# A change to a kernel

A Trainium2 kernel in raw Bass. Each change is traced through the code before it is run; then its result is given, and at the end why.

## The inputs

From the reference program:

~~~python
kernel_name = 'mk_gnn_preln_d2_gnn_r8_4f386d'
_drawn_inputs = setup_inputs
def setup_inputs(seed: int=0):
    np.random.seed(seed)
    _w = jnp.asarray
    def _rec_inputs():
        import jax
        import jax.numpy as jnp
        _gk = jax.random.key(seed)
        x = -0.0005121 + 1.001 * jax.random.normal(jax.random.fold_in(_gk, 1), (12500, 32), jnp.float32)
        src = jax.random.randint(jax.random.fold_in(_gk, 2), (400000,), 0, 12500, jnp.int32)
        dst = jax.random.randint(jax.random.fold_in(_gk, 3), (400000,), 0, 12500, jnp.int32)
        _o = jnp.argsort(dst, stable=True)
        src = src[_o]
        dst = dst[_o]
        edge_attr_32 = -9.77346e-05 + 0.999888 * jax.random.normal(jax.random.fold_in(_gk, 12), (400000, 32), jnp.float32)
        node_vec1 = jax.random.uniform(jax.random.fold_in(_gk, 13), (12500, 1), jnp.float32, 0.0, 0.999991)
        node_vec1_n2 = jax.random.uniform(jax.random.fold_in(_gk, 14), (12500, 1), jnp.float32, 0.0, 0.999991)
        return (x, src, dst, edge_attr_32, node_vec1, node_vec1_n2)
    x, src, dst, edge_attr_32, node_vec1, node_vec1_n2 = _rec_inputs()
    def _L0_gnn_setup():
        import jax, jax.numpy as jnp
        import numpy as np
        N_NODES = 12500
        N_EDGES = 200000
        D_FEAT = 32
        key = jax.random.key(seed)
        k1, k2, k3, k4, k5 = jax.random.split(key, 5)
        src_feats = jax.random.normal(k1, (N_NODES, D_FEAT), dtype=jnp.float32)
        cj = jax.random.uniform(k2, (N_NODES, 1), dtype=jnp.float32)
        ci = jax.random.uniform(k3, (N_NODES, 1), dtype=jnp.float32)
        src_idx = jax.random.randint(k4, (N_EDGES,), 0, N_NODES, dtype=jnp.int32)
        dst_idx = jax.random.randint(k5, (N_EDGES,), 0, N_NODES, dtype=jnp.int32)
        return {'src_feats': src_feats, 'cj': cj, 'ci': ci, 'src_idx': src_idx, 'dst_idx': dst_idx}
    _L0_gnn_all = _L0_gnn_setup()
    _L0_gnn_in = {k: v for k, v in _L0_gnn_all.items() if k in ()}
    del _L0_gnn_all
    def _L1_gnn_setup():
        import jax, jax.numpy as jnp
        import numpy as np
        N_NODES = 6250
        N_EDGES = 200000
        D_FEAT = 32
        key = jax.random.key(seed)
        k1, k2, k3, k4 = jax.random.split(key, 4)
        node_feat = jax.random.normal(k1, (N_NODES, D_FEAT), dtype=jnp.float32)
        edge_feat = jax.random.normal(k2, (N_EDGES, D_FEAT), dtype=jnp.float32)
        eps = jnp.zeros((1,), dtype=jnp.float32)
        src = jax.random.randint(k3, (N_EDGES,), 0, N_NODES, dtype=jnp.int64)
        dst = jax.random.randint(k4, (N_EDGES,), 0, N_NODES, dtype=jnp.int64)
        return {'node_feat': node_feat, 'edge_feat': edge_feat, 'eps': eps, 'src': src, 'dst': dst}
    _L1_gnn_all = _L1_gnn_setup()
    _L1_gnn_in = {k: v for k, v in _L1_gnn_all.items() if k in ('eps',)}
    del _L1_gnn_all
    return {'x': x, 'src': src, 'dst': dst, 'edge_attr_32': edge_attr_32, 'node_vec1': node_vec1, 'node_vec1_n2': node_vec1_n2, 'L1_gnn_eps': _L1_gnn_in['eps']}
def setup_inputs(seed=0):
    import zlib
    import numpy as np
    out = dict(_drawn_inputs(seed))
    spreads = {}
    factors = {}
    for name, (base, spread) in spreads.items():
        noise = np.random.default_rng([zlib.crc32(name.encode()), seed]).standard_normal(out[name].shape)
        drawn = base * np.exp(spread * noise) if base else spread * noise
        out[name] = jnp.asarray(drawn.astype(out[name].dtype))
    for name, factor in factors.items():
        out[name] = (out[name] * factor).astype(out[name].dtype)
    return out
~~~

## The kernel

This version passes the check below. Parts that the changes do not touch are left out, as marked.

~~~python
import concourse.bass as bass
from concourse import mybir
from contextlib import ExitStack
F32 = mybir.dt.float32
I32 = mybir.dt.int32
F16 = mybir.dt.float16
BF16 = mybir.dt.bfloat16
ALU = mybir.AluOpType
ACT = mybir.ActivationFunctionType
AX = mybir.AxisListType.X
LN_EPS = 1e-5
def gnn_two_layers(nc, x, src, dst, edge_attr, node_vec1, node_vec1_n2, eps, out):
    N, F = x.shape
    E = src.shape[0]
    P = 128
    J = 25
    UNITS = E // (P * J)
    SORTED = 3
    BATCHES = -(-UNITS // SORTED)
    LAST = UNITS - (BATCHES - 1) * SORTED
    PADDED = BATCHES * SORTED
    assert E == UNITS * P * J and UNITS <= P and BATCHES % 2 == 0
    ROUNDS = (BATCHES - 6) // 2
    SE = SORTED * J
    NP = 125
    C = N // NP
    CHUNKS = 4
    CC = C // CHUNKS
    assert N == NP * C and C == CHUNKS * CC
    BUCKETS = C // 2
    TILES = 2 * BUCKETS
    CAP = 2 * P
    SLOTS = TILES * P
    GROUP = 10
    HALF = GROUP // 2
    GROUPS = TILES // GROUP
    assert TILES == GROUPS * GROUP and GROUPS % 2 == 0 and GROUP % 2 == 0
    S = 3
    WIDE = S * F
    WS = 128
    WA = 320
    WT = 224
    UP = WA - WT
    Q = P // F
    QN = (P // Q) * C
    KQ = QN // WS
    assert Q * QN >= N and QN == KQ * WS
    ACC = QN + WA
    FARS = Q * KQ
    ROW = F + 1
    LAYERS = 2
    HELPED = CHUNKS - 1
    TO_INTEGER = 1.5 * 2.0 ** 23
    PAD = 10
    assert TILES % PAD == 0
    MESSAGES = 4
# ... lines 57 to 64 left out
    table0 = nc.dram_tensor("table0", (N, WIDE), BF16, kind="Internal").ap()
    table1 = nc.dram_tensor("table1", (N, F), F32, kind="Internal").ap()
    table0_v = table0.rearrange("(p c) f -> p c f", c=C)
    table1_v = table1.rearrange("(p c) f -> p c f", c=C)
    records = nc.dram_tensor("records", (BATCHES * SLOTS + 2 * SE * P, ROW), F32, kind="Internal").ap()
    records_b = records[0:BATCHES * SLOTS, :].rearrange("(b p t) w -> b p (t w)", p=P, t=TILES)
    ctx = ExitStack()
    with ctx:
        def sb(name, shape, dt=F32):
            return ctx.enter_context(nc.sbuf_tensor(name, shape, dt))
        def pb(name, shape, dt=F32):
            return ctx.enter_context(nc.psum_tensor(name, shape, dt))
        def sem(name):
            return ctx.enter_context(nc.semaphore(name))
        ident = sb("ident", [P, P])
        ident16 = sb("ident16", [P, P], F16)
        before = sb("before", [P, P], F16)
# ... lines 82 to 111 left out
        parts = sb("parts", [NP, C, WIDE], BF16)
# ... lines 113 to 135 left out
        second = sb("second", [P, SE])
        unhandled = sb("unhandled", [P, SE])
        outside = sb("outside", [P, SE])
        tile_rel = sb("tile_rel", [P, SE])
# ... lines 140 to 157 left out
        GE = GROUP * P
        SIZES = [2 * 2 * GE, 2 * GROUP * WA, MESSAGES * GROUP * WIDE, 2 * GE]
# ... lines 160 to 163 left out
        def dst_onehot(g, t):
            room = dst_room[:, g % 2, 0:WA] if t == 0 else dst_room[:, g % 2, WA + (t - 1) * WT:WA + t * WT]
            return room if g == 0 and t == 0 else room[:, 0:WT]
        sorted_message = arena[:, starts[2]:starts[2] + SIZES[2]].rearrange("p (k t w) -> p k t w", k=MESSAGES, t=GROUP)
        key_row = arena[0:NP, starts[3]:starts[3] + SIZES[3]].bitcast(F16).rearrange("p (k e) -> p k e", k=2)
        PIECE = CC * F
# ... lines 170 to 182 left out
        BANK = 512
# ... lines 184 to 190 left out
        far_spread = misc[:, WS:2 * WS]
        prefix = misc[:, 2 * WS:2 * WS + SORTED * BUCKETS]
        base_ps = candidates[1][:, 0:UNITS]
        most_ps = misc[0:1, 2 * WS:2 * WS + P]
        def per_layer(name):
            return [sem(f"{name}{l}") for l in range(LAYERS)]
        def per_half(name):
            return [sem(f"{name}_{h}") for h in range(2)]
        def per_layer_half(name):
            return [[sem(f"{name}{l}_{h}") for h in range(2)] for l in range(LAYERS)]
        x_loaded = [sem(f"x_loaded{k}") for k in range(CHUNKS)]
        small_loaded = sem("small_loaded")
# ... lines 203 to 208 left out
        record_loaded = per_layer_half("record_loaded")
        table_stored = per_layer("table_stored")
        scatters_begun = sem("scatters_begun")
        gathers_begun = sem("gathers_begun")
# ... lines 213 to 241 left out
        table_ready = sem("table_ready")
        part1_ready = sem("part1_ready")
        parts_ready = sem("parts_ready")
# ... lines 245 to 282 left out
        def chunk(k):
            return slice(k * CC, (k + 1) * CC)
        def per_node(t, k):
            return t[:, chunk(k)].unsqueeze(2).to_broadcast([NP, CC, F])
        def center(eng, k):
            return eng.tensor_tensor(centered[:, chunk(k), :], xs[:, chunk(k), :], per_node(mean, k), ALU.subtract)
        def add_product(eng, k):
            return eng.tensor_tensor(xs[:, chunk(k), :], xs[:, chunk(k), :], product[k], ALU.add)
        def is_first(b):
            return isinstance(b, int) and b == 0
        def left_after(b):
            return BATCHES - 1 - b if isinstance(b, int) else 2
        def over_batches(eng, body):
            for b in range(2):
                body(b, b, 1)
            with eng.Fori(0, ROUNDS) as r:
                body(r * 2 + 2, 0, r + 2)
                body(r * 2 + 3, 1, r + 2)
            for b in range(2 + 2 * ROUNDS, BATCHES):
                body(b, b % 2, b // 2 + 1)
        def ahead(l, b, h, u, g):
            if 0 <= g < GROUPS:
                return b, h, u, g
            if g >= GROUPS and l == 1 and left_after(b) > 0:
                return b + 1, 1 - h, u + h, g - GROUPS
            return None
        def over_groups(l, b, step):
            for g in range(-3 if l == 0 else -6 if is_first(b) else 0, GROUPS):
                step(g)
        def at_least(eng, semaphore, value):
            if not isinstance(value, int) or value > 0:
                eng.wait_ge(semaphore, value)
        def any_beyond(eng):
            eng.wait_ge(flag_ready, 1)
            return eng.value_load(any_far_i[0:1, 0:1], min_val=0, max_val=1)
        def is_last(b):
            return left_after(b) == 0
        def units_in(b):
            return LAST if is_last(b) else SORTED
        def all_units(b, u):
            return SORTED * (u - 1) + units_in(b)
        def batch_units(b):
            return bass.ds(b * SORTED, units_in(b))
        @block.sync
        def _(sp):
            def sp_at_least(semaphore, value):
                if not isinstance(value, int) or value > 0:
                    sp.wait_ge(semaphore, value)
                    sp.sem_inc(loads_begun, 1)
            def load_src_sorted(b, h):
                n = units_in(b)
                sp.dma_start(src_sorted[:, h, 0:n * J].rearrange("p (v j) -> p v j", j=J),
                             src_v[batch_units(b), :, :].rearrange("v p j -> p v j")).then_inc(src_sorted_loaded[h], 16)
            def load_stage(b, h):
                for v in range(units_in(b)):
                    sp.dma_start(stage[:, h, v * J:(v + 1) * J, 0:F],
                                 attr_v[bass.ds(b * SORTED + v, 1), :, :].rearrange("o p (j f) -> (o p) j f", f=F)).then_inc(stage_loaded[h], 16)
            def fill(b, h):
                sp.dma_start(records_b[bass.ds(b, 1), :, :].rearrange("o p (k n) -> (o p) k n", k=TILES // PAD),
                             pad[:].rearrange("p t w -> p (t w)").unsqueeze(1).to_broadcast([P, TILES // PAD, PAD * ROW])).then_inc(padded[h], 16)
            def load_record(l, b, h):
                sp.dma_start(record[:, h, :, :].rearrange("p t w -> p (t w)"),
                             records_b[bass.ds(b, 1), :, :].rearrange("o p n -> (o p) n")).then_inc(record_loaded[l][h], 16)
            load_src_sorted(0, 0)
            sp.dma_start(dst_first[:], dst.rearrange("(s n) -> s n", n=P * J)[:, 0:2]).then_inc(first_loaded, 16)
            sp.dma_start(dst_all[:, 0:SORTED, :], dst_pv[:, 0:SORTED, :]).then_inc(dst0_loaded, 16)
            load_stage(0, 0)
            sp_at_least(pad_ready, 2)
# ... lines 351 to 355 left out
            sp.dma_start(eps_in[:], eps.partition_broadcast(NP)).then_inc(small_loaded, 16)
            sp.dma_start(dst_all[:, SORTED:UNITS, :], dst_pv[:, SORTED:UNITS, :]).then_inc(dst_loaded, 16)
            load_src_sorted(1, 1)
            load_stage(1, 1)
            fill(1, 1)
            def step0(b, h, u):
                left = left_after(b)
                if left >= 2:
                    sp_at_least(scans_ready, b + 1)
                    load_src_sorted(b + 2, h)
                sp_at_least(scattered[h], 16 * J * all_units(b, u))
                sp_at_least(key_rows_ready[0], 2 * GROUPS * (b - 1))
                sp_at_least(dst_onehot_ready[0], GROUPS * (b - 1))
                load_record(0, b, h)
                if left >= 2:
                    load_stage(b + 2, h)
                    fill(b + 2, h)
            over_batches(sp, step0)
            def load_far(l, s):
                sp.dma_start(src_far[:], src_v[bass.ds(s, 1), :, :].rearrange("o p j -> (o p) j")).then_inc(far_loaded[l], 16)
                sp.dma_start(dst_far[:], dst_v[bass.ds(s, 1), :, :].rearrange("o p j -> (o p) j")).then_inc(far_loaded[l], 16)
                if l == 1:
                    sp.dma_start(attr.rearrange("p j f -> p (j f)"),
                                 attr_v[bass.ds(s, 1), :, :].rearrange("o p n -> (o p) n")).then_inc(far_loaded[l], 16)
            def far_loads(l):
                with sp.If(any_beyond(sp) > 0):
                    with sp.Fori(0, UNITS) as s:
                        sp_at_least(far_added[l], s * FARS + 1)
                        load_far(l, s)
                    sp_at_least(far_added[l], UNITS * FARS + 1)
# ... lines 386 to 392 left out
            def step1(b, h, u):
                left = left_after(b)
                if left >= 2:
                    sp_at_least(key_rows_ready[1], 2 * GROUPS * (b + 1))
                    sp_at_least(dst_onehot_ready[1], GROUPS * (b + 1))
                    sp_at_least(sum_ready, GROUPS * (b + 1))
                    load_record(1, b + 2, h)
# ... lines 400 to 402 left out
        def _(pool):
            pool.memset(zero[:], 0.0).then_inc(ln_eps_ready, 1)
            pool.memset(ln_eps[:], LN_EPS).then_inc(ln_eps_ready, 1)
            pool.memset(ident[:], 0.0).then_inc(pool_steps, 1)
            pool.memset(before[:], 0.5).then_inc(pool_steps, 1)
            pool.iota(bucket_iota[:], pattern=[[1, BUCKETS], [0, J]], base=0, channel_multiplier=0,
                      allow_small_or_imprecise_dtypes=True).then_inc(consts_ready, 1)
            pool.memset(not_first[:], 1.0).then_inc(pool_steps, 1)
            pool.wait_ge(pool_steps, 3)
            pool.affine_select(out=ident[:], in_=ident[:], compare_op=ALU.not_equal, fill=1.0, base=0,
                               pattern=[[-1, P]], channel_multiplier=1).then_inc(ident_ready, 1)
            pool.memset(not_first[:, :, 0:1], 0.0).then_inc(consts_ready, 1)
            pool.affine_select(out=before[:], in_=before[:], compare_op=ALU.is_ge, fill=-0.5, base=-1,
                               pattern=[[1, P]], channel_multiplier=-1).then_inc(consts_ready, 1)
            pool.memset(halves[:], 0.5).then_inc(consts_ready, 1)
            pool.memset(less_halves[:], -0.5).then_inc(consts_ready, 1)
            pool.iota(batch_start[:], pattern=[[SLOTS, BATCHES]], base=-TILES, channel_multiplier=0,
                      allow_small_or_imprecise_dtypes=True).then_inc(consts_ready, 1)
            pool.iota(trash[:], pattern=[[SE * P, 2], [P, SE]], base=BATCHES * SLOTS, channel_multiplier=1,
                      allow_small_or_imprecise_dtypes=True).then_inc(consts_ready, 1)
            pool.iota(window_iota[:], pattern=[[1, WA]], base=0, channel_multiplier=0,
                      allow_small_or_imprecise_dtypes=True).then_inc(consts_ready, 1)
            pool.iota(row_key[:], pattern=[[P, 2]], base=0, channel_multiplier=1,
                      allow_small_or_imprecise_dtypes=True).then_inc(consts_ready, 1)
            pool.iota(far_start[:], pattern=[[WS, FARS]], base=0, channel_multiplier=0,
                      allow_small_or_imprecise_dtypes=True).then_inc(consts_ready, 1)
            def scatter(b, h, u):
                pool.wait_ge(ranked, b + 1)
                pool.wait_ge(stage_loaded[h], 16 * all_units(b, u))
                pool.wait_ge(padded[h], 16 * u)
                pool.sem_inc(scatters_begun, 1)
                for e in range(units_in(b) * J):
                    pool.indirect_dma_start(
                        records, bass.IndirectOffsetOnAxis(ap=place_i[:, h, e:e + 1], axis=0),
                        stage[:, h, e, :], None).then_inc(scattered[h], 16)
            over_batches(pool, scatter)
            def far_gathers(l):
                with pool.If(any_beyond(pool) > 0):
                    pool.wait_ge(table_stored[l], 16 * CHUNKS)
                    with pool.Fori(0, UNITS) as s:
                        pool.wait_ge(far_loaded[l], (32 if l == 0 else 48) * (s + 1))
                        pool.sem_inc(gathers_begun, 1)
                        for j in range(J):
                            pool.indirect_dma_start(
                                message[:, j, :] if l == 0 else rows[:, j, :], None, table0 if l == 0 else table1,
                                bass.IndirectOffsetOnAxis(ap=src_far[:, j:j + 1], axis=0)).then_inc(far_gathered[l], 16)
            far_gathers(0)
            for k in range(HELPED):
                pool.wait_ge(product_ready, k + 1)
                add_product(pool, k).then_inc(x1_ready, 1)
                pool.wait_ge(mean_ready, k + 1)
                center(pool, k).then_inc(centered_ready, 1)
            far_gathers(1)
        @block.scalar
        def _(act):
            act.wait_ge(ln_eps_ready, 2)
            nc.scalar.activation(root_eps[:], ln_eps[:], ACT.Sqrt)
            def square(l, k):
                if l == 0 or k < HELPED:
                    act.wait_ge(centered_ready, l * CHUNKS + k + 1)
                else:
                    act.wait_ge(last_centered, 1)
                nc.scalar.activation(squares[k], centered[:, chunk(k), :], ACT.Square).then_inc(squares_ready, 1)
            def deviation(l, k):
                act.wait_ge(var_ready, l * CHUNKS + k + 1)
                nc.scalar.activation(std[:, chunk(k)], sumsq[:, chunk(k)], ACT.Sqrt, bias=ln_eps[0:NP, 0:1],
                                     scale=1.0 / F).then_inc(std_ready, 1)
            def table_part1(l, k):
                act.wait_ge(table_ready, l * CHUNKS + k + 1)
                nc.scalar.activation(parts[:, chunk(k), 0:F], centered[:, chunk(k), :], ACT.Copy).then_inc(part1_ready, 1)
            def store_table(l, k):
                if l == 0:
                    act.wait_ge(parts_ready, k + 1)
                    act.dma_start(table0_v[:, chunk(k), :], parts[:, chunk(k), :]).then_inc(table_stored[0], 16)
                else:
                    act.wait_ge(table_ready, CHUNKS + k + 1)
                    act.dma_start(table1_v[:, chunk(k), :], centered[:, chunk(k), :]).then_inc(table_stored[1], 16)
            def copy_prefix(b):
                act.wait_ge(prefix_ready, b + 1)
                nc.scalar.activation(prefix16[:, 0:units_in(b) * BUCKETS], prefix[:, 0:units_in(b) * BUCKETS], ACT.Copy).then_inc(prefix_copied, 1)
            def clear_acc(l):
                if l == 0:
                    act.wait_ge(keys_built, 2)
                else:
                    act.wait_ge(nodes_ready, CHUNKS)
                nc.scalar.activation(acc[:], zero[:, 0:1].to_broadcast([P, ACC]), ACT.Copy).then_inc(acc_zeroed, 1)
            for l in range(LAYERS):
                def node_rows():
                    for i in range(CHUNKS + 3):
                        if 0 <= i - 2 < CHUNKS:
                            deviation(l, i - 2)
                        if i < CHUNKS:
                            square(l, i)
                        if 0 <= i - 3 < CHUNKS:
                            if l == 1:
                                store_table(l, i - 3)
                            table_part1(l, i - 3)
# ... lines 500 to 502 left out
                def copy_keys(b, h, u, g):
                    nth = GROUPS * b + g
                    for k in range(2):
                        act.wait_ge(key_rows_ready[l], 2 * nth + k + 1)
                        if k == 0:
                            at_least(act, src_onehot_ready[l], 2 * nth - 2)
                        nc.scalar.activation(key_row[:, g % 2, k * HALF * P:(k + 1) * HALF * P],
                                             key_rows[k][0:NP, 0:HALF * P], ACT.Copy).then_inc(key_rows_copied[l], 1)
                def copy_candidates(b, h, u, g):
                    nth = GROUPS * b + g
                    at_least(act, sorted_done[l], nth - 3)
                    for k in range(2):
                        act.wait_ge(candidates_ready[l], 2 * nth + k + 1)
                        nc.scalar.activation(
                            sorted_message[:, (2 * h + g) % MESSAGES, k * HALF:(k + 1) * HALF, :],
                            candidates[k][:, 0:HALF * WIDE].rearrange("p (t w) -> p t w", t=HALF), ACT.Copy).then_inc(message_ready[l], 1)
                def first_part(b, h, u, g):
                    nth = GROUPS * b + g
                    at_least(act, sorted_done[l], nth - 3)
                    act.wait_ge(sum_ready, nth + 1)
                    nc.scalar.activation(sorted_message[:, (2 * h + g) % MESSAGES, :, 0:F], summed[:, (2 * h + g) % MESSAGES, :, :],
                                         ACT.Relu).then_inc(first_ready, 1)
                def second_part(b, h, u, g):
                    act.wait_ge(left_ready, GROUPS * b + g + 1)
                    nc.scalar.activation(sorted_message[:, (2 * h + g) % MESSAGES, :, F:2 * F], summed[:, (2 * h + g) % MESSAGES, :, :],
                                         ACT.Copy).then_inc(second_ready, 1)
                def copy_sorted(b, h):
                    act.wait_ge(sorted_done[l], GROUPS * (b + 1))
                    at_least(act, sorted_joined_ready[l], b)
                    nc.scalar.activation(sorted_sums[:], sorted_agg[h][0:WIDE, 0:WA], ACT.Copy).then_inc(sorted_copied[l], 1)
                if l == 0:
# ... lines 534 to 536 left out
                    clear_acc(0)
                else:
                    node_rows()
                    clear_acc(1)
                act.wait_ge(parts_ready, (l + 1) * CHUNKS)
                def step0(b, h, u):
                    if left_after(b) >= 2:
                        copy_prefix(b + 2)
                    def group(g):
                        if ahead(l, b, h, u, g + 3):
                            copy_keys(*ahead(l, b, h, u, g + 3))
                        if ahead(l, b, h, u, g + 2):
                            copy_candidates(*ahead(l, b, h, u, g + 2))
                    over_groups(l, b, group)
                    copy_sorted(b, h)
                def step1(b, h, u):
                    def group(g):
                        if ahead(l, b, h, u, g + 2):
                            second_part(*ahead(l, b, h, u, g + 2))
                        if ahead(l, b, h, u, g + 3):
                            first_part(*ahead(l, b, h, u, g + 3))
                        if g == 0 and not is_first(b):
                            copy_sorted(b - 1, 1 - h)
                        if ahead(l, b, h, u, g + 6):
                            copy_keys(*ahead(l, b, h, u, g + 6))
                    over_groups(l, b, group)
                over_batches(act, step0 if l == 0 else step1)
                if l == 1:
                    copy_sorted(BATCHES - 1, (BATCHES - 1) % 2)
                    with act.If(any_beyond(act) > 0):
                        with act.Fori(0, UNITS) as s:
                            act.wait_ge(far_sum, s + 1)
                            nc.scalar.activation(message[:, :, 0:F], attr, ACT.Relu).then_inc(far_first, 1)
                            act.wait_ge(far_left, s + 1)
                            nc.scalar.activation(message[:, :, F:2 * F], attr, ACT.Copy).then_inc(far_second, 1)
            for k in range(CHUNKS):
                act.wait_ge(result_ready, k + 1)
                act.dma_start(out_v[:, chunk(k), :], xs[:, chunk(k), :]).then_inc(out_stored, 16)
            act.wait_ge(out_stored, 16 * CHUNKS)
        @block.tensor
        def _(pe):
            pe.wait_ge(ident_ready, 1)
            pe.wait_ge(spread_ready, 1)
            nc.tensor.matmul(base_ps, spread[:], ident[0:UNITS, 0:UNITS], start=True, stop=True).then_inc(base_spread, 1)
            def prefixes(b):
                pe.wait_ge(scans_ready, b + 1)
                n = units_in(b)
                for v in range(n):
                    for w in range(n):
                        last = nc.tensor.matmul(prefix[:, v * BUCKETS:(v + 1) * BUCKETS],
                                                before[:] if w == v else halves[:] if w < v else less_halves[:],
                                                counts[:, w, J - 1:BUCKETS * J:J], start=(w == 0), stop=(w == n - 1))
                last.then_inc(prefix_ready, 1)
            pe.wait_ge(consts_ready, 5)
            prefixes(0)
            prefixes(1)
            pe.wait_ge(dve_consts, 4)
            for l in range(LAYERS):
                def turn_keys(b, h, u, g):
                    nth = GROUPS * b + g
                    if g == 0:
                        pe.wait_ge(record_loaded[l][h], 16 * u)
                    for k in range(2):
                        at_least(pe, key_rows_copied[l], 2 * nth - 1 + k if not (isinstance(nth, int) and nth == 0) else 0)
                        for t in range(HALF):
                            tile = g * GROUP + k * HALF + t
                            column = record16[:, h, tile, 2 * F:2 * F + 1].to_broadcast([P, NP])
                            last = nc.tensor.transpose(key_rows[k][0:NP, t * P:(t + 1) * P], column, ident16[:])
                        last.then_inc(key_rows_ready[l], 1)
                def pick(b, h, u, g):
                    nth = GROUPS * b + g
                    if isinstance(nth, int) and nth == 0:
                        pe.wait_ge(parts_ready, (l + 1) * CHUNKS)
                    pe.wait_ge(src_onehot_ready[l], 2 * nth + 2)
                    if l == 0:
                        for k in range(2):
                            at_least(pe, message_ready[l], 2 * nth - 1 + k if not (isinstance(nth, int) and nth == 0) else 0)
                            for t in range(HALF):
                                tile = k * HALF + t
                                bucket = (g * GROUP + tile) // 2
                                for o in range(2):
                                    last = nc.tensor.matmul(candidates[k][:, t * WIDE:(t + 1) * WIDE],
                                                            src_onehot[:, g % 2, o, tile * P:(tile + 1) * P],
                                                            parts[:, 2 * bucket + o, :], start=(o == 0), stop=(o == 1))
                            last.then_inc(candidates_ready[l], 1)
                    else:
                        at_least(pe, sum_ready, nth - 1)
                        for tile in range(GROUP):
                            bucket = (g * GROUP + tile) // 2
                            for n, (i, o) in enumerate([(i, o) for i in reversed(range(S)) for o in range(2)]):
                                last = nc.tensor.matmul(candidates[g % 2][:, tile * F:(tile + 1) * F],
                                                        src_onehot[:, g % 2, o, tile * P:(tile + 1) * P],
                                                        parts[:, 2 * bucket + o, i * F:(i + 1) * F],
                                                        start=(n == 0), stop=(n == 2 * S - 1))
                        last.then_inc(candidates_ready[l], 1)
                def products(b, h, u, g):
                    nth = GROUPS * b + g
                    agg = sorted_agg[h][0:WIDE, 0:WA]
                    if g == 0:
                        at_least(pe, sorted_copied[l], b - 1)
                    pe.wait_ge(dst_onehot_ready[l], nth + 1)
                    pe.wait_ge(message_ready[l], 2 * nth + 2 if l == 0 else nth + 1)
                    for t in range(GROUP):
                        into = agg if g == 0 and t == 0 else agg[:, UP * (t % 2):UP * (t % 2) + WT]
                        last = nc.tensor.matmul(into, sorted_message[:, (2 * h + g) % MESSAGES, t, :],
                                                dst_onehot(g, t), start=(g == 0 and t == 0),
                                                stop=(g == GROUPS - 1 and t == GROUP - 1))
                    last.then_inc(sorted_done[l], 1)
                def join_sorted(b):
                    pe.wait_ge(sorted_copied[l], b + 1)
                    if not is_first(b):
                        pe.wait_ge(acc_added[l], b)
                    nc.tensor.matmul(sorted_joined, join[:], sorted_sums[:], start=True, stop=True).then_inc(sorted_joined_ready[l], 1)
                def step0(b, h, u):
                    if left_after(b) >= 2:
                        prefixes(b + 2)
                    def group(g):
                        if ahead(l, b, h, u, g + 3):
                            turn_keys(*ahead(l, b, h, u, g + 3))
                        if g >= 0:
                            products(b, h, u, g)
                        if ahead(l, b, h, u, g + 2):
                            pick(*ahead(l, b, h, u, g + 2))
                    over_groups(l, b, group)
                    join_sorted(b)
                    if is_last(b):
                        pe.wait_ge(most_ready, 1)
                        nc.tensor.transpose(most_ps, most[:], ident[:]).then_inc(most_turned, 1)
                def step1(b, h, u):
                    def group(g):
                        if ahead(l, b, h, u, g + 6):
                            turn_keys(*ahead(l, b, h, u, g + 6))
                        if ahead(l, b, h, u, g + 4):
                            pick(*ahead(l, b, h, u, g + 4))
                        if g >= 0:
                            products(b, h, u, g)
                        if g == 1 and not is_first(b):
                            join_sorted(b - 1)
                    over_groups(l, b, group)
                over_batches(pe, step0 if l == 0 else step1)
                if l == 1:
                    join_sorted(BATCHES - 1)
                with pe.If(any_beyond(pe) > 0):
                    with pe.Fori(0, UNITS) as s:
                        with pe.Fori(0, FARS) as w:
                            if l == 0:
                                pe.wait_ge(far_gathered[l], 16 * J * (s + 1))
                            else:
                                pe.wait_ge(far_message, s + 1)
                            pe.wait_ge(far_onehot[l], s * FARS + w + 1)
# ... lines 687 to 696 left out
        def _(dve):
            steps = [0]
            def link(ins):
                steps[0] += 1
                ins.then_inc(dve_steps, 1)
                dve.wait_ge(dve_steps, steps[0])
            def mean_of(l, k):
                link(nc.vector.reduce_sum(sums[:, chunk(k)], xs[:, chunk(k), :], AX))
                last = nc.vector.tensor_scalar(mean[:, chunk(k)], sums[:, chunk(k)], 1.0 / F, None, ALU.mult)
                if l == 1 and k < HELPED:
                    last.then_inc(mean_ready, 1)
                else:
                    link(last)
                    center(nc.vector, k).then_inc(centered_ready if l == 0 else last_centered, 1)
            def sum_squares(l, k):
                dve.wait_ge(squares_ready, l * CHUNKS + k + 1)
                nc.vector.reduce_sum(sumsq[:, chunk(k)], squares[k], AX).then_inc(var_ready, 1)
            def table_rows(l, k):
                dve.wait_ge(std_ready, l * CHUNKS + k + 1)
                link(nc.vector.reciprocal(rstd[:, chunk(k)], std[:, chunk(k)]))
                if l == 0:
                    link(nc.vector.tensor_tensor(rstd[:, chunk(k)], rstd[:, chunk(k)], cj[:, chunk(k)], ALU.mult))
                nc.vector.scalar_tensor_tensor(centered[:, chunk(k), :], centered[:, chunk(k), :], 0.0,
                                               per_node(rstd, k), ALU.max, ALU.mult).then_inc(table_ready, 1)
            def table_parts(l, k):
                dve.wait_ge(part1_ready, l * CHUNKS + k + 1)
                part = [parts[:, chunk(k), i * F:(i + 1) * F] for i in range(S)]
                left = left_over[k % len(left_over)]
                link(nc.vector.tensor_tensor(left, centered[:, chunk(k), :], part[0], ALU.subtract))
                link(nc.vector.tensor_copy(part[1], left))
                nc.vector.tensor_tensor(part[2], left, part[1], ALU.subtract).then_inc(parts_ready, 1)
            def node_rows(l):
                for i in range(CHUNKS + 3):
                    if l == 0 and i == 0:
                        dve.wait_ge(small_loaded, 48)
                    if i < CHUNKS:
                        sum_squares(l, i)
                    if 0 <= i - 1 < CHUNKS:
                        table_rows(l, i - 1)
                    if 0 <= i - 2 < CHUNKS:
                        table_parts(l, i - 2)
            RANK1 = 8 + SORTED + 2 * SORTED - 1
            def rank_within(b, h, u):
                nth = [0]
                n = units_in(b)
                w = n * J
                def step(ins):
                    nth[0] += 1
                    ins.then_inc(rank1_steps, 1)
                    dve.wait_ge(rank1_steps, b * RANK1 + nth[0])
                dve.wait_ge(src_sorted_loaded[h], 16 * u)
                sources = src_sorted[:, h, 0:w]
                step(nc.vector.tensor_scalar(scaled[:, 0:w], sources, 1.0 / C, 0.5 / C - 0.5, ALU.mult, ALU.add))
                step(nc.vector.tensor_scalar(row_of[:, 0:w], scaled[:, 0:w], TO_INTEGER, TO_INTEGER, ALU.add, ALU.subtract))
                step(nc.vector.scalar_tensor_tensor(col_of[:, 0:w], row_of[:, 0:w], -float(C), sources, ALU.mult, ALU.add))
                step(nc.vector.tensor_scalar(scaled[:, 0:w], col_of[:, 0:w], 0.5, -0.25, ALU.mult, ALU.add))
                step(nc.vector.tensor_scalar(bucket_of[:, 0:w], scaled[:, 0:w], TO_INTEGER, TO_INTEGER, ALU.add, ALU.subtract))
                step(nc.vector.tensor_copy(bucket16[:, 0:w], bucket_of[:, 0:w]))
                step(nc.vector.scalar_tensor_tensor(odd[:, 0:w], bucket_of[:, 0:w], -2.0, col_of[:, 0:w], ALU.mult, ALU.add))
                step(nc.vector.scalar_tensor_tensor(src_key[:, 0:w], odd[:, 0:w], float(P), row_of[:, 0:w], ALU.mult, ALU.add))
                for v in range(n):
                    step(nc.vector.tensor_tensor(
                        in_bucket[:, v, :].rearrange("p (g j) -> p g j", j=J), bucket_iota[:],
                        bucket16[:, v * J:(v + 1) * J].unsqueeze(1).to_broadcast([P, BUCKETS, J]), ALU.is_equal))
                for v in range(n):
                    for some in (slice(0, BUCKETS * J // 2), slice(BUCKETS * J // 2, BUCKETS * J)):
                        last = nc.vector.tensor_tensor_scan(counts[:, v, some], not_first[:].rearrange("p g j -> p (g j)")[:, some],
                                                            in_bucket[:, v, some], 0.0, ALU.mult, ALU.add)
                        if v < n - 1 or some.start == 0:
                            step(last)
                last.then_inc(scans_ready, 1)
                assert n < SORTED or nth[0] == RANK1
            RANK2 = 2 * SORTED + 1 + 13
            def rank_all(b, h, u):
                nth = [0]
                n = units_in(b)
                w = n * J
                def step(ins):
                    nth[0] += 1
                    ins.then_inc(rank2_steps, 1)
                    dve.wait_ge(rank2_steps, b * RANK2 + nth[0])
                dve.wait_ge(prefix_copied, b + 1)
                for v in range(n):
                    step(nc.vector.tensor_tensor(
                        counts[:, v, :].rearrange("p (g j) -> p g j", j=J), counts[:, v, :].rearrange("p (g j) -> p g j", j=J),
                        prefix16[:, v * BUCKETS:(v + 1) * BUCKETS].unsqueeze(2).to_broadcast([P, BUCKETS, J]), ALU.add))
                for v in range(n):
                    step(nc.vector.tensor_tensor(counts[:, v, :], counts[:, v, :], in_bucket[:, v, :], ALU.mult))
                for v in range(n):
                    last = nc.vector.reduce_sum(rank[:, v * J:(v + 1) * J],
                                                counts[:, v, :].rearrange("p (g j) -> p j g", j=J), AX)
                step(last)
                rel = key[:, batch_units(b), :].rearrange("p o j -> p (o j)")
                r, q, q2, bad = rank[:, 0:w], place[:, 0:w], place2[:, 0:w], unhandled[:, 0:w]
                step(nc.vector.tensor_scalar(r, r, P + 0.25, TO_INTEGER, ALU.add, ALU.add))
                step(nc.vector.tensor_scalar(r, r, TO_INTEGER, None, ALU.subtract))
                step(nc.vector.tensor_scalar(q, r, float(TILES), batch_start[:, bass.ds(b, 1)], ALU.mult, ALU.add))
                step(nc.vector.scalar_tensor_tensor(q2, bucket_of[:, 0:w], 2.0, q, ALU.mult, ALU.add))
                step(nc.vector.tensor_scalar(second[:, 0:w], r, float(P + 1), None, ALU.is_ge))
                step(nc.vector.scalar_tensor_tensor(q, second[:, 0:w], 1.0 - P * TILES, q2, ALU.mult, ALU.add))
                step(nc.vector.scalar_tensor_tensor(tile_rel[:, 0:w], second[:, 0:w], -float(UP), rel, ALU.mult, ALU.add))
                step(nc.vector.tensor_scalar(outside[:, 0:w], tile_rel[:, 0:w], float(WT), None, ALU.is_ge))
                step(nc.vector.scalar_tensor_tensor(outside[:, 0:w], tile_rel[:, 0:w], 0.0, outside[:, 0:w], ALU.is_lt, ALU.max))
                step(nc.vector.scalar_tensor_tensor(bad, r, 1.0, outside[:, 0:w], ALU.is_lt, ALU.max))
                step(nc.vector.scalar_tensor_tensor(bad, r, float(CAP + 1), bad, ALU.is_ge, ALU.max))
                step(nc.vector.tensor_tensor(q2, q, trash[:, h, 0:w], ALU.subtract))
                step(nc.vector.tensor_tensor(q2, q2, bad, ALU.mult))
                at_least(dve, scattered[h], 16 * SE * (u - 1))
                nc.vector.tensor_tensor(place_i[:, h, 0:w], q, q2, ALU.subtract)
                nc.vector.tensor_copy(stage16[:, h, 0:w, 2 * F], src_key[:, 0:w])
                nc.vector.tensor_copy(stage16[:, h, 0:w, 2 * F + 1], tile_rel[:, 0:w])
                nc.vector.tensor_scalar(rel, bad, 16385.0, -1.0, ALU.mult, ALU.add).then_inc(ranked, 1)
                assert n < SORTED or nth[0] == RANK2
            for q in range(Q):
                last = nc.vector.memset(quarter[q * F:(q + 1) * F, :], float(q))
            link(last)
            link(nc.vector.memset(pad[:], 0.0))
            nc.vector.memset(pad16[:, :, 2 * F + 1:2 * F + 2], -1.0).then_inc(pad_ready, 2)
            dve.wait_ge(first_loaded, 16)
            nc.vector.tensor_copy(spread[:], dst_first[:, 0:1].to_broadcast([UNITS, P])).then_inc(spread_ready, 1)
            dve.wait_ge(consts_ready, 7)
            rank_within(0, 0, 1)
            nc.vector.memset(base[:, UNITS:PADDED], float(Q * QN))
            nc.vector.memset(key[:, UNITS:PADDED, :], -1.0)
            dve.wait_ge(base_spread, 1)
            link(nc.vector.tensor_copy(base[:, 0:UNITS], base_ps))
            base_v = base[:].rearrange("p (b v) -> p b v", v=SORTED)
            link(nc.vector.tensor_reduce(batch_base[:], base_v, AX, ALU.min))
            link(nc.vector.tensor_copy(base_v, batch_base[:].unsqueeze(2).to_broadcast([P, BATCHES, SORTED])))
            under_start = record[:, 1, :, :].rearrange("p t w -> p (t w)").bitcast(F16)
            def destination_keys(some):
                n = len(range(UNITS)[some])
                link(nc.vector.tensor_tensor(key[:, some, :], dst_all[:, some, :],
                                             base[:, some].unsqueeze(2).to_broadcast([P, n, J]), ALU.subtract))
                under = under_start[:, 0:n * J].rearrange("p (s j) -> p s j", j=J)
                link(nc.vector.tensor_scalar(under, key[:, some, :], 0.0, 16384.0, ALU.is_lt, ALU.mult))
                link(nc.vector.tensor_tensor(key[:, some, :], key[:, some, :], under, ALU.max))
            dve.wait_ge(dst0_loaded, 16)
            destination_keys(slice(0, SORTED))
            rank_all(0, 0, 1)
            for k in range(CHUNKS):
                dve.wait_ge(x_loaded[k], 16)
                mean_of(0, k)
            dve.wait_ge(dst_loaded, 16)
            destination_keys(slice(SORTED, UNITS))
            dve.sem_inc(keys_built, 2)
            rank_within(1, 1, 1)
            node_rows(0)
            rank_all(1, 1, 1)
            link(nc.vector.tensor_scalar(eps1[:], eps_in[:], 1.0, None, ALU.add))
            link(nc.vector.tensor_scalar(quarter_of[:], batch_base[:], float(QN), None, ALU.is_ge))
            for q in range(2, Q):
                link(nc.vector.scalar_tensor_tensor(quarter_of[:], batch_base[:], float(q * QN), quarter_of[:], ALU.is_ge, ALU.add))
            link(nc.vector.scalar_tensor_tensor(in_quarter[:], quarter_of[:], -float(QN), batch_base[:], ALU.mult, ALU.add))
            link(nc.vector.tensor_copy(local_i[:], in_quarter[:]))
            link(nc.vector.tensor_scalar(mine[:], quarter_of[:], quarter[:, 0:1], None, ALU.is_equal))
# ... lines 853 to 859 left out
            for q in range(Q):
                link(nc.vector.tensor_scalar(quarter_is[:, q:q + 1], quarter[:], float(q), None, ALU.is_equal))
            for l in range(LAYERS):
                def src_onehots(b, h, u, g):
                    nth = GROUPS * b + g
                    dve.wait_ge(key_rows_copied[l], 2 * nth + 2)
                    at_least(dve, candidates_ready[l], 2 * nth - 2 if l == 0 else nth - 1)
                    for o in range(2):
                        nc.vector.tensor_scalar(src_onehot[:, g % 2, o, :], key_row[:, g % 2, :], row_key[0:NP, o:o + 1],
                                                None, ALU.is_equal).then_inc(src_onehot_ready[l], 1)
                        if l == 0:
                            dve.wait_ge(src_onehot_ready[l], 2 * nth + o + 1)
                def dst_onehots(b, h, u, g):
# ... lines 873 to 879 left out
                    for t in range(GROUP):
                        tile = g * GROUP + t
                        last = nc.vector.tensor_scalar(dst_onehot(g, t), window_iota[:, 0:WA if tile == 0 else WT], dst_rel[:, h, tile:tile + 1],
                                                       None, ALU.is_equal)
                        if l == 0 and t % run == run - 1 and t < GROUP - 1:
                            last.then_inc(dst_paused[l], 1)
                            dve.wait_ge(dst_paused[l], nth * ((GROUP - 1) // run) + t // run + 1)
                    last.then_inc(dst_onehot_ready[l], 1)
                def add_attr(b, h, u, g):
                    nth = GROUPS * b + g
                    dve.wait_ge(candidates_ready[1], nth + 1)
                    if g == 0:
                        dve.wait_ge(record_loaded[1][h], 16 * u)
                    nc.vector.tensor_tensor(summed[:, (2 * h + g) % MESSAGES, :, :], candidates[g % 2][:, 0:GROUP * F].rearrange("p (t f) -> p t f", f=F),
                                            record[:, h, g * GROUP:(g + 1) * GROUP, 0:F], ALU.add).then_inc(sum_ready, 1)
                def after_first(b, h, u, g):
                    dve.wait_ge(first_ready, GROUPS * b + g + 1)
                    nc.vector.scalar_tensor_tensor(summed[:, (2 * h + g) % MESSAGES, :, :], summed[:, (2 * h + g) % MESSAGES, :, :], 0.0,
                                                   sorted_message[:, (2 * h + g) % MESSAGES, :, 0:F], ALU.max, ALU.subtract).then_inc(left_ready, 1)
                def third_part(b, h, u, g):
                    dve.wait_ge(second_ready, GROUPS * b + g + 1)
                    m = sorted_message[:, (2 * h + g) % MESSAGES, :, :]
                    nc.vector.tensor_tensor(m[:, :, 2 * F:3 * F], summed[:, (2 * h + g) % MESSAGES, :, :], m[:, :, F:2 * F],
                                            ALU.subtract).then_inc(message_ready[1], 1)
                def far_windows():
                    for j in range(J):
                        last = nc.vector.tensor_scalar(far_onehots[:, j, :], window_iota[:, 0:WS], far_key[:, j:j + 1], None, ALU.is_equal)
                    return last
                def add_sorted(b):
                    first = dve.value_load(local_i[0:1, bass.ds(b, 1)], min_val=0, max_val=QN - 1)
                    dve.wait_ge(sorted_joined_ready[l], b + 1)
                    if is_first(b):
                        dve.wait_ge(acc_zeroed, l + 1)
                    else:
                        dve.wait_ge(acc_added[l], b)
                    window = acc[:, bass.ds(first, WA)]
                    nc.vector.scalar_tensor_tensor(window, sorted_joined, mine[:, bass.ds(b, 1)], window, ALU.mult, ALU.add).then_inc(acc_added[l], 1)
                def step0(b, h, u):
                    if left_after(b) >= 2:
                        rank_within(b + 2, h, u + 1)
                    if is_last(b):
                        dve.wait_ge(ranked, BATCHES)
                        nc.vector.reduce_max(most[:], key[:].rearrange("p s j -> p (s j)"), AX).then_inc(most_ready, 1)
                    def group(g):
                        if ahead(l, b, h, u, g + 1):
                            dst_onehots(*ahead(l, b, h, u, g + 1))
                        if ahead(l, b, h, u, g + 3):
                            src_onehots(*ahead(l, b, h, u, g + 3))
# ... lines 928 to 930 left out
                    add_sorted(b)
                    if is_last(b):
                        dve.wait_ge(most_turned, 1)
                        link(nc.vector.reduce_max(any_far[:], most_ps, AX))
                        nc.vector.tensor_scalar(any_far_i[:], any_far[:], float(WS), None, ALU.is_ge).then_inc(flag_ready, 1)
                def step1(b, h, u):
                    def group(g):
# ... lines 938 to 941 left out
                        if ahead(l, b, h, u, g + 3):
                            add_attr(*ahead(l, b, h, u, g + 3))
                        if g == 2 and not is_first(b):
                            add_sorted(b - 1)
                        if ahead(l, b, h, u, g + 1):
# ... lines 947 to 957 left out
                with dve.If(any_beyond(dve) > 0):
                    dve.wait_ge(table_stored[l], 16 * CHUNKS)
                    dve.sem_inc(far_added[l], 1)
                    with dve.Fori(0, UNITS) as s:
                        dve.wait_ge(far_loaded[l], (32 if l == 0 else 48) * (s + 1))
                        keys = key[:, bass.ds(s, 1), :].rearrange("p o j -> p (o j)")
                        nc.vector.tensor_scalar(far[:], keys, float(WS), None, ALU.is_ge).then_inc(far_steps[l], 1)
                        dve.wait_ge(far_steps[l], 2 * s + 1)
                        nc.vector.scalar_tensor_tensor(far_dst[:], dst_far[:], 1.0, far[:], ALU.add, ALU.mult).then_inc(far_steps[l], 1)
                        if l == 1:
                            dve.wait_ge(far_gathered[l], 16 * J * (s + 1))
                            nc.vector.tensor_tensor(attr, attr, rows, ALU.add).then_inc(far_sum, 1)
                            dve.wait_ge(far_first, s + 1)
                            nc.vector.scalar_tensor_tensor(attr, attr, 0.0, message[:, :, 0:F],
# ... lines 972 to 975 left out
                        with dve.Fori(0, Q) as q:
                            with dve.Fori(0, KQ) as k:
# ... lines 978 to 988 left out
                                nc.vector.scalar_tensor_tensor(window, far_spread, quarter_is[:, bass.ds(q, 1)], window,
                                                               ALU.mult, ALU.add).then_inc(far_added[l], 1)
                    dve.wait_ge(far_added[l], UNITS * FARS + 1)
                dve.sem_inc(acc_final, 1)
                dve.wait_ge(carry_ready, l + 1)
                link(nc.vector.tensor_tensor(acc[:, 0:WA], acc[:, 0:WA], sorted_joined, ALU.add))
                def read_nodes(k):
                    turned = acc[:, 0:QN].rearrange("p (r c) -> p c r", c=C)[:, chunk(k), :]
                    nc.vector.transpose(nodes[k], turned).then_inc(nodes_ready, 1)
                if l == 0:
                    for k in range(CHUNKS):
                        read_nodes(k)
                    for i in range(CHUNKS + 1):
                        if i < CHUNKS:
                            dve.wait_ge(nodes_ready, i + 1)
                            nc.vector.tensor_tensor(product[i], product[i], per_node(ci, i), ALU.mult).then_inc(product_ready, 1)
                        if 0 <= i - 1 < HELPED:
                            dve.wait_ge(x1_ready, i)
# ... lines 1007 to 1017 left out
_INS = ['x', 'src', 'dst', 'edge_attr_32', 'node_vec1', 'node_vec1_n2', 'L1_gnn_eps']
def kernel(**inputs):
# ... lines 1020 to 1024 left out
    for name in _INS:
        a = np.ascontiguousarray(inputs[name])
        arrays[f"in_{name}"] = a
        args.append(nc.dram_tensor(f"in_{name}", a.shape, mybir.dt.from_np(a.dtype), kind="ExternalInput").ap())
    out = nc.dram_tensor("out", inputs['x'].shape, F32, kind="ExternalOutput").ap()
# ... lines 1030 to 1033 left out
~~~

## The check

Each version is built for the chip and then run in the instruction-level simulator with its race detector on. The run must end, and the outputs must be finite and agree with the reference within bounds. A version can fail by a data race, a semaphore race, a deadlock, NaN or inf, wrong values, a read of memory that it has not written, or a refusal by the build. The simulator fills memory that was never written with NaN and refuses most reads of bytes that still belong to an earlier tile.

## Change 1, to the kernel above

~~~diff
--- before.py
+++ after.py
@@ -319,6 +319,8 @@
             return left_after(b) == 0
         def units_in(b):
             return LAST if is_last(b) else SORTED
+        def up(b):
+            return 0 if is_last(b) and LAST < SORTED else UP
         def all_units(b, u):
             return SORTED * (u - 1) + units_in(b)
         def batch_units(b):
@@ -637,7 +639,7 @@
                     pe.wait_ge(dst_onehot_ready[l], nth + 1)
                     pe.wait_ge(message_ready[l], 2 * nth + 2 if l == 0 else nth + 1)
                     for t in range(GROUP):
-                        into = agg if g == 0 and t == 0 else agg[:, UP * (t % 2):UP * (t % 2) + WT]
+                        into = agg if g == 0 and t == 0 else agg[:, up(b) * (t % 2):up(b) * (t % 2) + WT]
                         last = nc.tensor.matmul(into, sorted_message[:, (2 * h + g) % MESSAGES, t, :],
                                                 dst_onehot(g, t), start=(g == 0 and t == 0),
                                                 stop=(g == GROUPS - 1 and t == GROUP - 1))
@@ -794,7 +796,7 @@
                 step(nc.vector.scalar_tensor_tensor(q2, bucket_of[:, 0:w], 2.0, q, ALU.mult, ALU.add))
                 step(nc.vector.tensor_scalar(second[:, 0:w], r, float(P + 1), None, ALU.is_ge))
                 step(nc.vector.scalar_tensor_tensor(q, second[:, 0:w], 1.0 - P * TILES, q2, ALU.mult, ALU.add))
-                step(nc.vector.scalar_tensor_tensor(tile_rel[:, 0:w], second[:, 0:w], -float(UP), rel, ALU.mult, ALU.add))
+                step(nc.vector.scalar_tensor_tensor(tile_rel[:, 0:w], second[:, 0:w], -float(up(b)), rel, ALU.mult, ALU.add))
                 step(nc.vector.tensor_scalar(outside[:, 0:w], tile_rel[:, 0:w], float(WT), None, ALU.is_ge))
                 step(nc.vector.scalar_tensor_tensor(outside[:, 0:w], tile_rel[:, 0:w], 0.0, outside[:, 0:w], ALU.is_lt, ALU.max))
                 step(nc.vector.scalar_tensor_tensor(bad, r, 1.0, outside[:, 0:w], ALU.is_lt, ALU.max))
~~~

### Trace

1. The diff by hunk.
 - Hunk 1 adds the Python helper `up(b)`. It yields 0 for the last batch when `LAST < SORTED`, otherwise `UP`. No buffer is touched.
 - Hunk 2 alters the PSUM column offset of `into` in `products` (PE, `sorted_agg[h]`, both layers).
 - Hunk 3 alters the immediate in the `tile_rel` step of `rank_all` (DVE, SBUF).

2. Constants. `P*J` = 3200, so `UNITS` = 400000/3200 = 125. `BATCHES` = ceil(125/3) = 42 and `LAST` = 125 - 123 = 2. `UP` = 320 - 224 = 96. `C` = 100, `BUCKETS` = 50, `TILES` = 100, `GROUPS` = 10, `ROUNDS` = 18. The condition `LAST < SORTED` is 2 < 3, so the change is live.

3. Which `b` values reach `up`? `over_batches` passes ints 0 and 1, then symbolic `r * 2 + 2` and `r * 2 + 3` covering batches 2..37, then ints 38..41. For a symbolic `b`, `left_after` returns 2, so `is_last` is False and `up` is 96. For 0, 1 and 38..40 it is also 96. Only `b` = 41 gives 0. No symbolic value is used as a Python condition.

4. Do producer and consumer see the same `b`? `products(b, h, u, g)` is called directly, not through `ahead`, in both `step0` and `step1`, so batch 41 groups get `b` = 41. On DVE the printed calls are `rank_all(0, 0, 1)` and `rank_all(1, 1, 1)`; the later calls lie in omitted lines of `step0`. The function uses `b` for `batch_units(b)`, `units_in(b)` and the semaphore counts, so batch 41 must be ranked with int 41 for `LAST` to apply. Both layers read the same `records`, written once by `scatter`, so layer 1 must use offset 0 too, and it does.

5. DVE immediate: `-float(0)` is -0.0. `second` is 0 or 1, so the product is a signed zero and `tile_rel` = `rel`. The engine, operands and number of `step` calls are unchanged, hence the waits on `rank2_steps` hold.

6. Is a second-tile edge placed rightly? Take batch 41, rank 140, `rel` 198. Before: stored 102, columns 96..319, landing at 198. Now: stored 198, one-hot over `window_iota[:, 0:WT]`, columns 0..223, landing at 198. Even tiles keep offset 0 both ways. The sum lands at the same column, and `add_sorted` places that window at `local_i` as before.

7. Do edges fall outside 224 now? Batch 41 has 6400 edges at about 32 per node, so about 200 nodes. The spread of its first node is about sqrt(400000*0.016*0.984)/32, roughly 2.5 nodes. `rel` therefore stays near 0..205, below 224. If one did exceed it, `outside` would send it to `trash`, and `rel` becomes 16384, which raises `any_far` and the far path. Second-tile edges with `rel` under 96, formerly outside, are now inside, so nothing is lost. Values below 224 are exact in fp16.

8. PSUM bits. Could columns 224..319 be unwritten in batch 41? With `g == 0 and t == 0`, `into` is all of `agg`, 320 columns, `start=True`, and `dst_onehot(0, 0)` is `WA` wide. This writes every column and sets its bits. Later matmuls with `start=False` add at 0:224. By the Trainium skill's PSUM page, a matmul without `first_mm` accumulates where the bit is set. The tail holds zeros from the first tile, which has no `rel` above 223. `copy_sorted` reads 0:320, all written.

9. Shapes and order. At `t` = 1, `into` is `agg[:, 0:224]` against `room[:, 0:WT]`: 224 against 224. Repeated writes to the same columns come from PE alone; the TensorE page states that matmuls start and complete in program order. Here 320 fp32 columns are 1280 bytes of a 2048-byte bank. No wait or increment moved.

10. Any other consumer of `UP`? The printed ones are its definition and the two edited lines. The head of `dst_onehots` is omitted, but its printed comparison uses `dst_rel` without an offset by `t`, and `dst_onehot(g, t)` locates only SBUF storage. Padding slots hold -1 and match no column.

11. Weighing. The paired offsets agree, the window of 224 covers the last batch's roughly 200 nodes, and no synchronization changed. The riskiest access is the odd tile's accumulation at columns 0:224 in batch 41, closed by the full-width `start=(g == 0 and t == 0)` matmul and the matching `-float(up(b))`. The forecast is a pass.

Verdict before the run: it passes the check (chance of passing: 96 in 100).

### Result

The version failed with a data race.

~~~text
RaceCondition: Single-core race (core 0)
WRITE(parts) without proper synchronization with prior op READ(parts) that updates table_stored0 to 16, but this WRITE only waited on table_stored0 >= 0. The prior op is SDMA packets on HWDGE queue of Activation (qActDynamicHW) engines 0,1,2,3,4 (#0 on engine 0).
Prior Instruction I-2468 : ACT DMACopy wait:S[parts_ready]>=1 out=[dt.bfloat16@table0_set:[[9600, 125], [1, 2400]]] in=[dt.bfloat16@parts_set:[[9600, 125], [1, 2400]]] queue=qActDynamicHW mode=Copy oob_is_err=True cce_op=AluOpType.bypass single_packet=False ant_dge_precooked=True  update:S[table_stored0]+=16
Current Instruction I-3557 : ACT Activation wait:S[table_ready]>=5 out=[dt.bfloat16@parts_set:[[9600, 125], [96, 25], [1, 32]]] in=[dt.float32@centered_set:[[3200, 125], [1, 800]], 0, 1, 0] func=ActivationFunctionType.Copy  update:S[part1_ready]++1
~~~

## Trying a fix

The message pairs I-2468, the layer-0 store of one chunk of `parts` into `table0` (raising `table_stored0` to 16), with I-3557, `table_part1(1, 0)`, which waits only for `table_ready` 5. Printed waits on `table_stored` all lie inside `any_beyond` branches. `before`, `halves` and `less_halves` centre each rank, so tile two began near node 100 of batch 41's roughly 200; with `UP` 96, some buckets had `tile_rel` below 0, hence `bad`, key 16384 and flag 1. The `tile_rel` line with `-float(up(b))` removes those, so the flag is evidently 0 and the waits are skipped. ACT needs an unconditional wait for all four stores, 64. After its `parts_ready` wait it precedes layer 1's writes; DVE's follow through `part1_ready`. Indexed by `l`, it also mends layer 1's unwaited store.

~~~diff
--- before.py
+++ after.py
@@ -542,4 +542,5 @@
                     clear_acc(1)
                 act.wait_ge(parts_ready, (l + 1) * CHUNKS)
+                act.wait_ge(table_stored[l], 16 * CHUNKS)
                 def step0(b, h, u):
                     if left_after(b) >= 2:
~~~

ACT now sees all four stores complete, count 64, before it can start layer 1, so their reads of `parts` precede every new write. The stores should already be issued there: ACT's left-out lines all precede the wait, so no deadlock is expected. No increment changes. The remaining risk is another ordering that only the far path supplied, perhaps on buffers whose aliases or loads stand in left-out lines; that keeps the forecast a likely pass rather than a certain one. Chance of passing: 84 in 100.

The patched version passed the check.

The pass confirms that ordering the stores removes the report; the flag's value was not printed, and the patched version was not run on a chip. It cures the fault but orders more than needed: ACT now holds its batch work in both layers until the stores are complete. For the reported race, a wait for `table_stored[0]` at 64 in `table_part1` at `l` 1, `k` 0 would do. Issue of layer 0's stores before the wait rests on left-out lines. The `table_stored[1]` wait is not proven separately.

## Why change 1 failed

A DMA's read of its source is ordered before a compute engine's later write by a wait on its completion, made by that engine or by one whose later work it waits for; here nothing else ordered the two. A wait inside a runtime branch orders nothing in a run that skips the branch.

Before the change, DVE executed `dve.wait_ge(table_stored[l], 16 * CHUNKS)` inside its `If`. That wait preceded the DVE work leading to layer 1's `table_ready`, and so protected ACT. The Trainium skill's DMA page agrees that only the full completion count shows a DMA is done.

Checker only: in the printed code `table0` is read solely by `far_gathers(0)`, under the same flag, so a spoiled `table0` would not reach `out` (not run).

The trace in hindsight. Step 7 held the key and stopped short: "Second-tile edges with `rel` under 96, formerly outside, are now inside, so nothing is lost." It had just said that outside edges raise `any_far`, yet followed only the sums and never asked what else the branch does when its flag turns 0. It also never worked out how common such edges were.

Step 9's "No wait or increment moved" is true of the text and misleading about the run: a wait evidently no longer executes. Step 11's "no synchronization changed" repeats it, and its riskiest access, the odd tile's accumulation, was not the one that failed. The patched version passed with both `up(b)` offsets in place, and the window, PSUM and one-hot checks in steps 6, 8 and 9 stand.

To carry over. When a change alters the data that decides a runtime branch, list the waits inside that branch and check that every buffer reuse after it is still ordered when the branch is skipped.
